# A change to a kernel

A Trainium2 kernel in Tile. Each change is traced through the code before it is run; then its result is given, and at the end why.

## The inputs

From the reference program:

~~~python
kernel_name = 'mk_recurrent_d1_jaxref_r2_0768df'
_drawn_inputs = setup_inputs
def setup_inputs(seed: int=0):
    np.random.seed(seed)
    _w = jnp.asarray
    def _L0_attn_setup():
        import jax, jax.numpy as jnp
        import numpy as np
        B, T, D, R = (8, 1024, 1024, 4)
        key = jax.random.key(seed)
        ks = jax.random.split(key, 9)
        u = jax.random.normal(ks[0], (B, T, D), dtype=jnp.float32)
        a = 3.0 + 0.2 * jax.random.uniform(ks[1], (D,), dtype=jnp.float32)
        b = 0.02 * jax.random.normal(ks[2], (D,), dtype=jnp.float32)
        c = 0.02 * jax.random.normal(ks[3], (D,), dtype=jnp.float32)
        d = 0.02 * jax.random.normal(ks[4], (D,), dtype=jnp.float32)
        gate_w = jax.random.normal(ks[5], (D, D), dtype=jnp.float32) / np.float32(np.sqrt(D))
        gate_b = jnp.zeros((D,), dtype=jnp.float32)
        d_lr_u = 0.02 * jax.random.normal(ks[6], (D, R), dtype=jnp.float32)
        d_lr_v = 0.02 * jax.random.normal(ks[7], (R, D), dtype=jnp.float32)
        return {'u': u, 'a': a, 'b': b, 'c': c, 'd': d, 'gate_w': gate_w, 'gate_b': gate_b, 'd_lr_u': d_lr_u, 'd_lr_v': d_lr_v}
    _L0_attn_in = _L0_attn_setup()
    def _L0_ffn_setup():
        import jax, jax.numpy as jnp
        import numpy as np
        TOP_K = 2
        key = jax.random.key(seed)
        ks = jax.random.split(key, 5)
        B, S, D, INTER, E = (4, 1024, 1024, 1024, 8)
        x = jax.random.normal(ks[0], (B, S, D), dtype=jnp.float32)
        w1 = jax.random.normal(ks[1], (INTER, D), dtype=jnp.float32) * (1.0 / np.sqrt(D))
        w3 = jax.random.normal(ks[2], (INTER, INTER), dtype=jnp.float32) * (1.0 / np.sqrt(INTER))
        w2 = jax.random.normal(ks[3], (D, INTER), dtype=jnp.float32) * (1.0 / np.sqrt(INTER))
        wr = jax.random.normal(ks[4], (E, D), dtype=jnp.float32) * (1.0 / np.sqrt(D))
        return {'x': x, 'w1': w1, 'w3': w3, 'w2': w2, 'wr': wr}
    _L0_ffn_in = _L0_ffn_setup()
    _d = {'L0_attn_u': _L0_attn_in['u'], 'L0_attn_a': _L0_attn_in['a'], 'L0_attn_b': _L0_attn_in['b'], 'L0_attn_c': _L0_attn_in['c'], 'L0_attn_d': _L0_attn_in['d'], 'L0_attn_gate_w': _L0_attn_in['gate_w'], 'L0_attn_gate_b': _L0_attn_in['gate_b'], 'L0_attn_d_lr_u': _L0_attn_in['d_lr_u'], 'L0_attn_d_lr_v': _L0_attn_in['d_lr_v'], 'L0_ffn_w1': _L0_ffn_in['w1'], 'L0_ffn_w3': _L0_ffn_in['w3'], 'L0_ffn_w2': _L0_ffn_in['w2'], 'L0_ffn_wr': _L0_ffn_in['wr']}
    _x0 = _d['L0_attn_u']
    _d['L0_attn_u'] = jax.random.normal(jax.random.fold_in(jax.random.key(seed), 1), (4, 1024, 1024), dtype=_x0.dtype)
    del _x0
    return _d
def setup_inputs(seed=0):
    import zlib
    import numpy as np
    out = dict(_drawn_inputs(seed))
    spreads = {'L0_attn_gate_b': (0.0, 0.8)}
    factors = {'L0_attn_a': 8.0,
     'L0_attn_b': 8.0,
     'L0_attn_c': 8.0,
     'L0_attn_gate_w': 4.385,
     'L0_attn_d_lr_u': 8.0,
     'L0_attn_d_lr_v': 8.0,
     'L0_ffn_w1': 7.842,
     'L0_ffn_w3': 2.955,
     'L0_ffn_wr': 8.0}
    for name, (base, spread) in spreads.items():
        noise = np.random.default_rng([zlib.crc32(name.encode()), seed]).standard_normal(out[name].shape)
        drawn = base * np.exp(spread * noise) if base else spread * noise
        out[name] = jnp.asarray(drawn.astype(out[name].dtype))
    for name, factor in factors.items():
        out[name] = (out[name] * factor).astype(out[name].dtype)
    return out
~~~

## The kernel

This version passes the check below.

~~~python
import heapq
from collections import deque
from contextlib import ExitStack
import concourse.bass as bass
import concourse.tile as tile
from concourse import mybir
from concourse.masks import make_identity
from concourse._compat import with_exitstack
F32 = mybir.dt.float32
I32 = mybir.dt.int32
U32 = mybir.dt.uint32
AF = mybir.ActivationFunctionType
ALU = mybir.AluOpType
AX = mybir.AxisListType
P = 128
Q = 256
SB = 4 * Q
@with_exitstack
def kernel_body(
    ctx: ExitStack,
    tc: tile.TileContext,
    x: bass.AP,
    xT: bass.AP,
    vecs: bass.AP,
    gw: bass.AP,
    lr_u: bass.AP,
    lr_v: bass.AP,
    w1: bass.AP,
    w3: bass.AP,
    w2: bass.AP,
    wr: bass.AP,
    out: bass.AP,
    T: int,
):
    NTOK, D = x.shape
    KD = D // P
    CG = wr.shape[2]
    E = 8
    R = lr_u.shape[2]
    NS = NTOK // SB
    H = 512
    NT = SB // P
    EPS = 1e-5
    HB = ((0, 0), (0, 1), (1, 0), (1, 1))
    class Pinned:
        def __init__(self, engine):
            self.engine = engine
        def __getattr__(self, name):
            f = getattr(self.engine, name)
            def call(*args, **kwargs):
                r = f(*args, **kwargs)
                tc.keep_in_program_order(r)
                return r
            return call
    nc = tc.nc
    pe, dve, act, pool, sync = (
        Pinned(e) for e in (nc.tensor, nc.vector, nc.scalar, nc.gpsimd, nc.sync)
    )
    const = ctx.enter_context(tc.tile_pool(name="const", bufs=1))
    sp = ctx.enter_context(tc.tile_pool(name="sp", bufs=1))
    cp = ctx.enter_context(tc.tile_pool(name="cp", bufs=2))
    dramp = ctx.enter_context(tc.tile_pool(name="dramp", bufs=1, space=bass.MemoryType.DRAM))
    ps_x = ctx.enter_context(tc.tile_pool(name="ps_x", bufs=2, space=bass.MemoryType.PSUM))
    ps_z = ctx.enter_context(tc.tile_pool(name="ps_z", bufs=2, space=bass.MemoryType.PSUM))
    ps_y = ctx.enter_context(tc.tile_pool(name="ps_y", bufs=1, space=bass.MemoryType.PSUM))
    ps_sm = ctx.enter_context(tc.tile_pool(name="ps_sm", bufs=1, space=bass.MemoryType.PSUM))
    ps_acc = ctx.enter_context(tc.tile_pool(name="ps_acc", bufs=1, space=bass.MemoryType.PSUM))
    class Held:
        def __init__(self, home, uses):
            self.home, self.uses = home, uses
            self.tile = home.popleft()
        def __getitem__(self, key):
            return self.tile[key]
        def drop(self):
            assert self.uses > 0
            self.uses -= 1
            if self.uses == 0:
                self.home.append(self.tile)
    NB, NQ = 21, 14
    blocks = deque(
        const.tile([P, 4, 2 * Q], F32, tag=f"b{i}", name=f"b{i}") for i in range(NB)
    )
    quarters = deque(
        const.tile([P, 2 * Q], F32, tag=f"q{i}", name=f"q{i}") for i in range(NQ)
    )
    def block(uses=1):
        return Held(blocks, uses)
    def quarter(uses=1):
        return Held(quarters, uses)
    ident = const.tile([P, P], F32, tag="ident", name="ident")
    make_identity(nc, ident)
    ones = const.tile([P, P], F32, tag="ones", name="ones")
    pool.memset(ones, 1.0)
    sel = const.tile([P, E], F32, tag="sel", name="sel")
    ids_i = const.tile([P, E], I32, tag="ids_i", name="ids_i")
    nc.gpsimd.iota(ids_i, pattern=[[1, E]], base=0, channel_multiplier=0)
    ids = const.tile([P, E], F32, tag="ids", name="ids")
    wr_sb = const.tile([P, KD, CG], F32, tag="wr", name="wr_sb")
    vec_sb = const.tile([P, 5, KD], F32, tag="vec", name="vec_sb")
    lru_sb = const.tile([P, KD, R], F32, tag="lru", name="lru_sb")
    usum = const.tile([P, KD, T // H], F32, tag="usum", name="usum")
    ug8 = const.tile([P, KD, E], F32, tag="ug8", name="ug8")
    y = const.tile([P, KD, E], F32, tag="y", name="y")
    acc = [ps_acc.tile([P, H], F32, tag=f"acc{n}", name=f"acc{n}") for n in range(2)]
    todo = []
    seq = [0]
    def at(place, f, *args):
        seq[0] += 1
        heapq.heappush(todo, (place, seq[0], f, args))
    def run_todo(place):
        while todo and todo[0][0] <= place:
            p, _, f, args = heapq.heappop(todo)
            g = f(*args)
            if hasattr(g, "__next__"):
                resume(p, g)
    def resume(p, g):
        step = next(g, None)
        if step is not None:
            at(p + step, resume, p + step, g)
    order = {"u": (1, 2, 5, 6, 7, 4, 3), "m": (1, 5, 6, 2, 7, 4, 3)}
    line = []
    for i in order["u"]:
        line += [("u", 0, i, i == 1), ("g", 0, i, i == 1)]
    line += [("m", 0, i, False) for i in order["m"]]
    for sb in range(1, NS):
        line += [("u", sb, i, False) for i in order["u"]]
        line += [("m", sb, i, False) for i in order["m"]]
    start = {}
    n = 0
    for kind, sb, i, plain in line:
        start[kind, sb, i] = n
        n += 8 if plain else 7
    END = n
    xn = {}
    gates = {}
    def load_xn(sb, I, J, uses):
        t = block(uses)
        sync.dma_start(t.tile, xT[sb, I, J])
        xn[sb, I, J] = t
    def scales(v, w):
        sd = sp.tile([P, w], F32, tag=f"sd{w}", name="sd")
        act.activation(sd, v, AF.Sqrt)
        r0 = sp.tile([P, w], F32, tag=f"r{w}", name="r0")
        dve.reciprocal(r0, sd)
        e = sp.tile([P, w], F32, tag=f"e{w}", name="e")
        dve.tensor_mul(e, r0, r0)
        dve.tensor_mul(e, e, v)
        dve.tensor_scalar(e, e, -0.5, 1.5, ALU.mult, ALU.add)
        return r0, e
    def part(t, a):
        return t[:, 2 * a : 2 * a + 2, :].rearrange("p b (k n) -> p (b k) n", n=Q)
    bc0 = {}
    def stats0(I, a, xb):
        mv = sp.tile([P, 2, 2], F32, tag="mv", name=f"mv_{I}{a}")
        for tt in range(2):
            xt = xb[:, 2 * tt : 2 * tt + 2, :]
            bn = sp.tile([P, 2, nc.vector.BN_STATS_DIM], F32, tag=f"bn{tt}", name=f"bn_{I}{a}{tt}")
            for n in range(2):
                dve.bn_stats(bn[:, n, :], xt[:, n, :])
            dve.bn_aggr(mv[:, tt, :], bn)
        xb.drop()
        v = sp.tile([P, 2], F32, tag="v2", name=f"v_{I}{a}")
        dve.tensor_scalar(v, mv[:, :, 1], EPS, None, ALU.add)
        dg = quarter()
        for tt in range(2):
            dve.tensor_scalar(
                dg[:, tt * P : (tt + 1) * P], ident, mv[:, tt, 0:1], None, ALU.mult
            )
        if I == 0:
            bc = acc[a].rearrange("p (s n) -> p s n", s=2)
        else:
            bc = ps_sm.tile([P, 2, Q], F32, tag="sm", name=f"bc_{I}{a}")
        pe.matmul(bc[:, 0, :], ones, dg[:, 0:Q], start=True, stop=True, skip_group_check=True)
        r0, e = scales(v, 2)
        dve.tensor_mul(e, e, r0)
        for tt in range(2):
            dve.tensor_scalar(
                dg[:, (2 + tt) * P : (3 + tt) * P], ident, e[:, tt : tt + 1], None, ALU.mult
            )
        pe.matmul(bc[:, 1, :], ones, dg[:, Q : 2 * Q], start=True, stop=True, skip_group_check=True)
        dg.drop()
        bc0[I, a] = bc
    def norm0(I, a, J):
        p = part(xn[0, I, J], a)
        bc = bc0[I, a]
        dve.tensor_tensor(p, p, bc[:, 0:1, :].to_broadcast([P, 4, Q]), ALU.subtract)
        dve.tensor_tensor(p, p, bc[:, 1:2, :].to_broadcast([P, 4, Q]), ALU.mult)
    def stats(sb, bcs):
        sums = sp.tile([P, NT], F32, tag="sums", name=f"sums_{sb}")
        sq = sp.tile([P, NT], F32, tag="sq", name=f"sq_{sb}")
        st = sp.tile([P, 2, NT], F32, tag="st", name=f"st_{sb}")
        xbs = []
        for n in range(NT // 2):
            xb = block()
            row = sb * SB + n * 2 * P
            sync.dma_start(
                xb.tile.rearrange("p (t h) d -> p t (h d)", t=2),
                x[row : row + 2 * P, :].rearrange("(t p) d -> p t d", p=P),
            )
            if n == 0:
                yield 4
            else:
                yield 1
            for tt in range(2):
                t = 2 * n + tt
                xt = xb[:, 2 * tt : 2 * tt + 2, :].rearrange("p h d -> p (h d)")
                act.activation(xt, xt, AF.Identity, accum_out=sums[:, t : t + 1])
                yield 0.5
                dve.tensor_scalar(
                    st[:, 0, t : t + 1], sums[:, t : t + 1], -1.0 / D, None, ALU.mult
                )
                yield 0.5
                act.activation(
                    xt, xt, AF.Square, bias=st[:, 0, t : t + 1], accum_out=sq[:, t : t + 1]
                )
                yield 1
            xb.drop()
        yield 1
        v = sp.tile([P, NT], F32, tag="v8", name=f"v_{sb}")
        dve.tensor_scalar(v, sq, 1.0 / D, EPS, ALU.mult, ALU.add)
        r0, e = scales(v, NT)
        yield 1
        dve.tensor_mul(st[:, 1, :], r0, e)
        ts = ps_sm.tile([2 * NT, P], F32, tag="sm", name=f"ts_{sb}")
        yield 1
        pe.transpose(ts, st.rearrange("p s t -> p (s t)"), ident)
        stT = sp.tile([2 * NT, P], F32, tag="stT", name=f"stT_{sb}")
        yield 1
        dve.tensor_copy(stT, ts)
        flat = dramp.tile([2 * NT, P], F32, tag=f"flat_{sb}", name=f"flat_{sb}")
        yield 0.5
        sync.dma_start(flat, stT)
        bc = block(16)
        sync.dma_start(
            bc.tile.rearrange("p (s h) n -> p s (h n)", s=2),
            flat.rearrange("(o s t) p -> o s (t p)", o=1, s=2).to_broadcast([P, 2, SB]),
        )
        bcs[sb] = bc
    def norm(sb, bcs):
        bc = bcs[sb]
        for I, J in HB:
            for a in range(2):
                p = part(xn[sb, I, J], a)
                m = bc[:, I : I + 1, a * Q : (a + 1) * Q].to_broadcast([P, 4, Q])
                r = bc[:, 2 + I : 3 + I, a * Q : (a + 1) * Q].to_broadcast([P, 4, Q])
                pool.tensor_tensor(p, p, m, ALU.add)
                bc.drop()
                yield 1.5
                dve.tensor_tensor(p, p, r, ALU.mult)
                bc.drop()
                yield 0.5
    def route(sb):
        plT = ps_sm.tile([P, Q], F32, tag="sm", name=f"plT_{sb}")
        for k in range(KD):
            J, b, kt = k // 4, k // 2 % 2, k % 2
            for g in range(4):
                I, a = g // 2, g % 2
                pe.matmul(
                    plT[g * CG : (g + 1) * CG, :],
                    wr_sb[:, k, :],
                    xn[sb, I, J][:, 2 * a + b, kt * Q : (kt + 1) * Q],
                    start=(k == 0),
                    stop=(k == KD - 1),
                )
            if k % 2:
                yield 1
        for IJ in HB:
            xn[(sb,) + IJ].drop()
        lgT = sp.tile([P, Q], F32, tag="lgT", name=f"lgT_{sb}")
        dve.tensor_copy(lgT, plT)
        yield 1
        pl = ps_sm.tile([P, 2, P], F32, tag="sm", name=f"pl_{sb}")
        for h in range(2):
            pe.transpose(pl[:, h, :], lgT[:, h * P : (h + 1) * P], ident)
        yield 1
        N8 = 8
        lg = sp.tile([P, N8, E], F32, tag="lg", name=f"lg_{sb}")
        for h in range(2):
            dve.tensor_copy(
                lg.rearrange("p (g h) e -> p g h e", h=2)[:, :, h, :],
                pl[:, h, :].rearrange("p (g e) -> p g e", e=CG)[:, :, 0:E],
            )
        mx = sp.tile([P, N8, 8], F32, tag="mx", name=f"mx_{sb}")
        ix = sp.tile([P, N8, 8], U32, tag="ix", name=f"ix_{sb}")
        for t in range(N8):
            dve.max(mx[:, t, :], lg[:, t, :])
            dve.max_index(ix[:, t, :], mx[:, t, :], lg[:, t, :])
            if t % 2:
                yield 1
        ixf = sp.tile([P, N8, 2], F32, tag="ixf", name=f"ixf_{sb}")
        dve.tensor_copy(ixf, ix[:, :, 0:2])
        df = sp.tile([P, N8], F32, tag="df", name=f"df_{sb}")
        dve.tensor_sub(df, mx[:, :, 0], mx[:, :, 1])
        yield 1
        g = sp.tile([P, 2, N8], F32, tag="g", name=f"g_{sb}")
        act.activation(g[:, 0, :], df, AF.Sigmoid)
        act.activation(g[:, 1, :], df, AF.Sigmoid, scale=-1.0)
        oh = sp.tile([P, 2, N8, E], F32, tag="oh", name=f"oh_{sb}")
        c = cp.tile([P, N8, CG], F32, tag="C", name=f"C_{sb}")
        pool.memset(c, 0.0)
        for j in range(2):
            dve.tensor_tensor(
                oh[:, j],
                ids.unsqueeze(1).to_broadcast([P, N8, E]),
                ixf[:, :, j : j + 1].to_broadcast([P, N8, E]),
                ALU.is_equal,
            )
            yield 1
            dve.tensor_mul(
                oh[:, j], oh[:, j], g[:, j, :].unsqueeze(2).to_broadcast([P, N8, E])
            )
            yield 1
        dve.tensor_add(c[:, :, 0:E], oh[:, 0], oh[:, 1])
        gates[sb] = c
    raw = {1: (0, 0), 2: (1, 0), 3: (1, 1)}
    weights = {"w1": w1, "gw": gw, "w3": w3}
    kept = {}
    op_t = {}
    op_ts = {}
    T_OF = ((1, 0, None), (3, None, 0), (3, 1, None), (2, None, 1))
    T_AT = (1, 2, 4, 6)
    def load_w(name, KN, uses):
        t = block(uses)
        sync.dma_start(t.tile, weights[name][KN])
        return t
    def t_sum(o, t, s, j):
        p, q, e = T_OF[j]
        pool.tensor_tensor(o.tile, t[:, p], t[:, q] if q is not None else s[e].tile, ALU.subtract)
    def keep_quarter(name, i, j, o):
        d = dramp.tile([P, 2 * Q], F32, tag=f"{name}_{i}_{j}", name=f"{name}_{i}_{j}")
        sync.dma_start(d, o.tile)
        kept[name, i, j] = d
        o.drop()
    def keep_block(name, i, t):
        d = dramp.tile([P, 4, 2 * Q], F32, tag=f"{name}_T{i}", name=f"{name}_T{i}")
        sync.dma_start(d, t.tile)
        kept[name, i] = d
        t.drop()
    def fresh_sums(kind, i, t, keep, lead):
        name = {"u": "w1", "g": "gw"}[kind]
        s = []
        place = start[kind, 0, i] - lead
        for j in range(4):
            o = quarter(1 + (j < 2) + keep)
            t_sum(o, t, s, j)
            s.append(o)
            if j in (1, 3):
                s[(j - 1) // 2 if j == 1 else 1].drop()
            op_ts[kind, 0, i, j] = o
            if keep:
                at(start[kind, 0, i] + 2 * T_AT[j], keep_quarter, name, i, j, o)
            if j < 3:
                yield (T_AT[j + 1] - T_AT[j]) * 2
        t.drop()
    def sub(eng, out, p, q, n=2):
        for h in range(0, 4, 4 // n):
            eng.tensor_tensor(
                out[:, h : h + 4 // n], p[:, h : h + 4 // n], q[:, h : h + 4 // n], ALU.subtract
            )
            yield 1
    def load_kept(kind, sb, i):
        name = {"u": "w1", "m": "w3"}[kind]
        t = block()
        sync.dma_start(t.tile, weights[name][raw[i]] if i in raw else kept[name, i])
        op_t[kind, sb, i] = t
    def load_kept_sum(kind, sb, i, j):
        o = quarter()
        sync.dma_start(o.tile, kept[{"u": "w1", "m": "w3"}[kind], i, j])
        op_ts[kind, sb, i, j] = o
    def first_weights(kind, name):
        keep = name == "w1"
        def S(i):
            return start[kind, 0, i]
        b = {}
        def load(key, KN, uses):
            b[key] = load_w(name, KN, uses)
        def one():
            op_t[kind, 0, 1] = b[1]
        def kept_sums_1():
            s = []
            for j in range(4):
                o = quarter(1 + (j < 2))
                t_sum(o, b[1], s, j)
                s.append(o)
                if j == 1:
                    s[0].drop()
                if j == 3:
                    s[1].drop()
                at(S(1) + 12 + 3 * j, keep_quarter, name, 1, j, o)
                yield 3
            b[1].drop()
        def two():
            op_t[kind, 0, 2] = b[2]
        def five():
            yield from sub(pool, b[5], b[5], b[1])
            b[1].drop()
            op_t[kind, 0, 5] = b[5]
            if keep:
                keep_block(name, 5, b[5])
        def six():
            yield from sub(dve, b[6], b[6], b[5])
            b[5].drop()
            op_t[kind, 0, 6] = b[6]
            if keep:
                keep_block(name, 6, b[6])
        def seven():
            yield from sub(pool, b[7], b[6], b[7])
            b[6].drop()
            op_t[kind, 0, 7] = b[7]
            if keep:
                keep_block(name, 7, b[7])
        def four():
            yield from sub(dve, b[4], b[4], b[6])
            b[6].drop()
            op_t[kind, 0, 4] = b[4]
            if keep:
                keep_block(name, 4, b[4])
        def three():
            op_t[kind, 0, 3] = b[3]
        off = 0 if kind == "u" else 1
        load(1, (0, 0), 2 + keep)
        one()
        if keep:
            at(S(1) + 2, kept_sums_1)
        at(-20 + off, lambda: load(2, (1, 0), 2))
        at(-19, two)
        at(-12 + off, lambda: load(5, (0, 1), 3 + keep))
        at(S(5) - 20, five)
        at(2 + off, lambda: load(6, (1, 1), 4 + keep))
        at(S(6) - 16, six)
        at(S(6) - 3 + off, lambda: load(7, (0, 0), 2 + keep))
        at(S(7) - 12, seven)
        at(S(6) + 3 + off, lambda: load(4, (1, 0), 2 + keep))
        at(S(7) - 4, four)
        at(S(3) - 14, lambda: load(3, (1, 1), 2))
        at(S(3) - 13, three)
        for i in order["u"][1:]:
            lead = 6
            at(S(i) + 2 - lead, lambda i=i: fresh_sums(kind, i, op_t[kind, 0, i], keep, lead))
    def prepare_w3(place, step):
        def sums(i, t):
            s = []
            for j in range(4):
                o = quarter(1 + (j < 2))
                t_sum(o, t, s, j)
                s.append(o)
                if j == 1:
                    s[0].drop()
                if j == 3:
                    s[1].drop()
                at(now[0] + 2, keep_quarter, "w3", i, j, o)
                now[0] += step
                yield step
            t.drop()
        def wait(p):
            now[0] += p
            return p
        def diff(out, p, q):
            for h in range(4):
                pool.tensor_tensor(out[:, h], p[:, h], q[:, h], ALU.subtract)
                yield wait(step)
        now = [place]
        b1 = load_w("w3", (0, 0), 2)
        t1 = load_w("w3", (0, 1), 3)
        yield wait(5)
        yield from sums(1, b1)
        yield from diff(t1, t1, b1)
        b1.drop()
        keep_block("w3", 5, t1)
        t2 = load_w("w3", (1, 1), 4)
        yield from sums(5, t1)
        yield from diff(t2, t2, t1)
        t1.drop()
        keep_block("w3", 6, t2)
        b2 = load_w("w3", (1, 0), 1)
        yield from sums(6, t2)
        t3 = load_w("w3", (0, 0), 2)
        yield from sums(2, b2)
        yield from diff(t3, t2, t3)
        t2.drop()
        keep_block("w3", 7, t3)
        t4 = load_w("w3", (1, 0), 2)
        yield from sums(7, t3)
        yield from diff(t4, t4, t2)
        t2.drop()
        keep_block("w3", 4, t4)
        b3 = load_w("w3", (1, 1), 1)
        yield from sums(4, t4)
        yield from sums(3, b3)
    S_OF = {
        1: (0, 0),
        2: (0, 1),
        4: (1, 1),
        5: "s1",
        6: "s2",
        3: "s4",
        7: "s3",
    }
    left = {}
    left_q = {}
    A_AT = (1, 2, 4, 5)
    def s1(kind, sb, n):
        a21, a22 = left[kind, sb, (1, 0)], left[kind, sb, (1, 1)]
        o = block(1 + n)
        for q in (3, 0, 1, 2):
            dve.tensor_tensor(o[:, q], a21[:, q], a22[:, q], ALU.add)
            if q == 0:
                yield 0.5
        a21.drop()
        a22.drop()
        left[kind, sb, "s1"] = o
    def s2(kind, sb, n):
        p, a11 = left[kind, sb, "s1"], left[kind, sb, (0, 0)]
        o = block(2 * n)
        for q in (2, 3, 0, 1):
            dve.tensor_tensor(o[:, q], p[:, q], a11[:, q], ALU.subtract)
            if q == 3:
                yield 0.5
        p.drop()
        a11.drop()
        left[kind, sb, "s2"] = o
    def s4(kind, sb, n):
        o, a12 = left[kind, sb, "s2"], left[kind, sb, (0, 1)]
        for h in (2, 0):
            dve.tensor_tensor(
                o[:, h : h + 2], a12[:, h : h + 2], o[:, h : h + 2], ALU.subtract
            )
            yield 1
        a12.drop()
        left[kind, sb, "s4"] = o
    def s3(kind, sb, n):
        a11, a21 = left[kind, sb, (0, 0)], left[kind, sb, (1, 0)]
        o = block(n)
        for h in (2, 0):
            dve.tensor_tensor(
                o[:, h : h + 2], a11[:, h : h + 2], a21[:, h : h + 2], ALU.subtract
            )
            yield 1
        a11.drop()
        a21.drop()
        left[kind, sb, "s3"] = o
    def left_sums(kind, sb, i, n):
        a = left[kind, sb, S_OF[i]]
        s = []
        for j in range(4):
            o = quarter(n + (1, 1, 0, 0)[j])
            if j == 0:
                pool.tensor_tensor(o.tile, a[:, 2], a[:, 3], ALU.add)
            elif j == 1:
                pool.tensor_tensor(o.tile, s[0].tile, a[:, 0], ALU.subtract)
                s[0].drop()
            elif j == 2:
                pool.tensor_tensor(o.tile, a[:, 0], a[:, 2], ALU.subtract)
            else:
                pool.tensor_tensor(o.tile, a[:, 1], s[1].tile, ALU.subtract)
                s[1].drop()
            s.append(o)
            left_q[kind, sb, i, j] = o
            if j < 3:
                yield 2 * (A_AT[j + 1] - A_AT[j])
    def small(ps, A, B, start, stop, rows_first):
        for mt in range(2):
            for kt in range(2):
                w, m = (A, B) if rows_first else (B, A)
                pe.matmul(
                    ps[:, mt * Q : (mt + 1) * Q],
                    w[:, kt * Q + mt * P : kt * Q + (mt + 1) * P],
                    m[:, kt * Q : (kt + 1) * Q],
                    start=(start and mt == 0 and kt == 0),
                    stop=(stop and mt == 1 and kt == 1),
                    skip_group_check=True,
                )
    tiles = {}
    class Half:
        def __init__(self, kind, sb, i, plain):
            self.kind, self.sb, self.i, self.plain = kind, sb, i, plain
            self.tag = f"{kind}{sb}_{i}"
            self.rows_first = kind == "m"
        def begin(self):
            kind, sb, i = self.kind, self.sb, self.i
            src = kind if kind != "g" else "u"
            self.A = left[src, sb, S_OF[i]]
            self.src = src
            self.t = op_t[kind, sb, i]
            self.X = ps_x.tile([P, 2 * Q], F32, tag="X", name=f"X_{self.tag}")
            self.Z = ps_z.tile([P, 2 * Q], F32, tag="Z", name=f"Z_{self.tag}")
            self.prev, self.dst = targets(kind, sb, i)
        def first(self, q, ps):
            if self.prev is None:
                act.copy(self.dst[:, q], ps)
            else:
                dve.tensor_add(self.dst[:, q], ps, self.prev[:, q])
            if self.plain:
                self.whole(q)
        def more(self, q, ps):
            dve.tensor_add(self.dst[:, q], ps, self.dst[:, q])
            self.whole(q)
        def whole(self, q):
            whole(self.kind, self.sb, self.i, q)
        def step(self, n):
            if n == 0:
                self.begin()
            A, t = self.A, self.t
            ts = [op_ts.get((self.kind, self.sb, self.i, j)) for j in range(4)]
            s = [left_q.get((self.src, self.sb, self.i, j)) for j in range(4)]
            def go(ps, a, b, start, stop):
                small(ps, a, b, start, stop, self.rows_first)
            if self.plain:
                q = n // 2
                ps = self.X if q % 2 == 0 else self.Z
                go(ps, A[:, q // 2 * 2 + n % 2], t[:, n % 2 * 2 + q % 2], n % 2 == 0, n % 2 == 1)
                if n % 2:
                    self.first(q, ps)
            elif n == 0:
                go(self.X, A[:, 0], t[:, 0], True, False)
                self.first(0, self.X)
            elif n == 1:
                go(self.Z, s[0].tile, ts[0].tile, True, False)
                self.first(3, self.Z)
                s[0].drop()
                ts[0].drop()
            elif n == 2:
                go(self.X, s[1].tile, ts[1].tile, False, False)
                self.first(1, self.X)
                s[1].drop()
                ts[1].drop()
            elif n == 3:
                Y = ps_y.tile([P, 2 * Q], F32, tag="Y", name=f"Y_{self.tag}")
                go(Y, A[:, 1], t[:, 2], True, True)
                self.more(0, Y)
            elif n == 4:
                go(self.X, s[2].tile, ts[2].tile, False, False)
                self.more(3, self.X)
                s[2].drop()
                ts[2].drop()
            elif n == 5:
                go(self.Z, s[3].tile, t[:, 3], False, True)
                self.more(1, self.Z)
                s[3].drop()
            elif n == 6:
                go(self.X, A[:, 3], ts[3].tile, False, True)
                self.first(2, self.X)
                self.whole(2)
                ts[3].drop()
            if n == (7 if self.plain else 6):
                self.A.drop()
                t.drop()
    def targets(kind, sb, i):
        T = tiles
        k = (kind, sb)
        uses = {"u": {"c11": 3, "c12": 2, "c21": 2, "c22": 2}}.get(kind, {})
        def new(name):
            T[k + (name,)] = block(uses.get(name, 1))
            return T[k + (name,)]
        early2 = order["u" if kind == "g" else kind].index(2) < order[
            "u" if kind == "g" else kind
        ].index(6)
        if i == 1:
            return None, new("c21" if early2 else "c11")
        if i == 5:
            return None, new("c22")
        if i == 2:
            if early2:
                return T[k + ("c21",)], new("c11")
            return T[k + ("c11",)], T[k + ("c11",)]
        if i == 6:
            c12 = new("c12")
            if early2:
                return T[k + ("c21",)], T[k + ("c21",)]
            return T[k + ("c11",)], new("c21")
        if i == 3:
            return T[k + ("c12",)], T[k + ("c12",)]
        return T[k + ("c21",)], T[k + ("c21",)]
    def whole(kind, sb, i, q):
        k = (kind, sb)
        if i == 6:
            c12, c21, c22 = (tiles[k + (n,)] for n in ("c12", "c21", "c22"))
            dve.tensor_add(c12[:, q], c22[:, q], c21[:, q])
        elif i == 7:
            c21, c22 = (tiles[k + (n,)] for n in ("c21", "c22"))
            dve.tensor_add(c22[:, q], c22[:, q], c21[:, q])
            done(kind, sb, 1, 1, q, c22)
        elif i == 2:
            done(kind, sb, 0, 0, q, tiles[k + ("c11",)])
        elif i == 4:
            done(kind, sb, 1, 0, q, tiles[k + ("c21",)])
        elif i == 3:
            done(kind, sb, 0, 1, q, tiles[k + ("c12",)])
    here = [0]
    def done(kind, sb, I, J, q, c):
        if kind == "u":
            act.activation(c[:, q], c[:, q], AF.Silu)
            if q == 2:
                left["m", sb, (I, J)] = c
        elif kind == "m":
            act.activation(c[:, q], c[:, q], AF.Silu)
            if q == 2:
                at(here[0] + 3, scatter, sb, I, J, c)
        elif q == 2:
            at(here[0] + 1, gated, sb, I, J, c)
    def scatter(sb, I, J, c):
        for a in range(2):
            for mt in range(2):
                g = a * 2 + mt
                pe.matmul(
                    acc[J][g * CG : (g + 1) * CG, :],
                    gates[sb][:, I * 4 + g, :],
                    c[:, 2 * a : 2 * a + 2, mt * Q : (mt + 1) * Q],
                    start=(sb, I, J) in scattered_first,
                    stop=(sb, I, J) in scattered_last,
                )
        c.drop()
    scattered_first = ((0, 0, 0), (0, 1, 1))
    scattered_last = ((NS - 1, 1, 0), (NS - 1, 0, 1))
    def gated(sb, I, J, c):
        xb = xn[sb, I, J]
        for b in range(2):
            for mt in range(2):
                m = J * 4 + b * 2 + mt
                def piece(t):
                    return t.tile.rearrange("p (a b) (m n) -> p a b m n", b=2, n=Q)[:, :, b, mt, :]
                act.activation(piece(c), piece(c), AF.Sigmoid, bias=vec_sb[:, 4, m : m + 1])
                yield 1
                dve.scalar_tensor_tensor(
                    piece(c),
                    piece(c),
                    1.0,
                    piece(xb),
                    ALU.mult,
                    ALU.mult,
                    accum_out=usum[:, m, sb * 2 + I : sb * 2 + I + 1],
                )
                if sb == 0 and I == 0:
                    dve.tensor_copy(ug8[:, m, :], piece(c)[:, 0, 0:E])
                yield 0.5
        xb.drop()
        c.drop()
    def recurrence():
        av, bv, cv, dv = (vec_sb[:, i, :] for i in range(4))
        lrv = block()
        lrv_sb = lrv.tile.rearrange("p a n -> p (a n)")[0:R, 0:D]
        sync.dma_start(lrv_sb, lr_v)
        um = const.tile([P, KD], F32, tag="um", name="um")
        dve.tensor_reduce(um, usum, AX.X, ALU.add)
        dve.tensor_scalar(um, um, 1.0 / T, None, ALU.mult)
        yield 2
        pr = ps_sm.tile([R, 1], F32, tag="sm", name="pr")
        for k in range(KD):
            pe.matmul(pr, lru_sb[:, k, :], um[:, k : k + 1], start=(k == 0), stop=(k == KD - 1))
        yield 2
        rk = const.tile([R, 1], F32, tag="rk", name="rk")
        dve.tensor_copy(rk, pr)
        yield 2
        pd = ps_sm.tile([P, KD], F32, tag="sm", name="pd")
        for m in range(KD):
            pe.matmul(pd[:, m : m + 1], lrv_sb[:, m * P : (m + 1) * P], rk, start=True, stop=True)
        lrv.drop()
        yield 2
        deff = const.tile([P, KD], F32, tag="deff", name="deff")
        dve.scalar_tensor_tensor(deff, pd, 1.0 / max(1.0, float(R)), dv, ALU.mult, ALU.add)
        aa = const.tile([P, KD], F32, tag="aa", name="aa")
        act.activation(aa, av, AF.Tanh)
        yield 1
        first = const.tile([P, KD], F32, tag="first", name="first")
        dve.tensor_scalar(first, aa, 1e-6, None, ALU.max)
        dve.reciprocal(first, first)
        dve.tensor_mul(first, first, aa)
        def along(v):
            return v.unsqueeze(2).to_broadcast([P, KD, E])
        yield 1
        bu = const.tile([P, KD, E], F32, tag="bu", name="bu")
        dve.tensor_mul(bu, ug8, along(bv))
        dve.tensor_mul(bu[:, :, 0], bu[:, :, 0], first)
        yield 1
        aab = const.tile([P, KD, E], F32, tag="aab", name="aab")
        dve.tensor_copy(aab, along(aa))
        s = const.tile([P, KD, E], F32, tag="s", name="s")
        for k in range(KD):
            if k % 2 == 0:
                yield 1
            dve.tensor_tensor_scan(s[:, k, :], aab[:, k, :], bu[:, k, :], 0.0, ALU.mult, ALU.add)
        yield 1
        dve.tensor_mul(s, s, along(cv))
        yield 1
        dve.tensor_mul(y, ug8, along(deff))
        yield 1
        dve.tensor_add(y, y, s)
    x0 = {}
    def load_x0(I, a):
        xb = block()
        row = I * H + a * 2 * P
        sync.dma_start(
            xb.tile.rearrange("p (t h) d -> p t (h d)", t=2),
            x[row : row + 2 * P, :].rearrange("(t p) d -> p t d", p=P),
        )
        x0[I, a] = xb
    def consts():
        sync.dma_start(wr_sb, wr)
        sync.dma_start(vec_sb, vecs)
        sync.dma_start(lru_sb, lr_u)
        dve.tensor_reduce(
            sel, ident.rearrange("p (g e) -> p e g", e=CG)[:, 0:E, :], AX.X, ALU.add
        )
        dve.tensor_copy(ids, ids_i)
    def copy_rows(n):
        lo = max(n * 2 * P, E)
        sync.dma_start(out[lo : (n + 1) * 2 * P, :], x[lo : (n + 1) * 2 * P, :])
    USES = {(0, 0): 4, (0, 1): 3, (1, 0): 3, (1, 1): 3}
    G = {(0, 0): 2, (0, 1): 2, (1, 0): 1, (1, 1): 2}
    load_x0(0, 0)
    load_x0(0, 1)
    load_xn(0, 0, 0, USES[0, 0] + G[0, 0])
    first_weights("u", "w1")
    first_weights("g", "gw")
    at(-25, load_xn, 0, 0, 1, USES[0, 1] + G[0, 1])
    at(-18, load_x0, 1, 0)
    at(-17, load_x0, 1, 1)
    at(-16, load_xn, 0, 1, 0, USES[1, 0] + G[1, 0])
    at(-15, load_xn, 0, 1, 1, USES[1, 1] + G[1, 1])
    at(-10, lambda: stats0(0, 0, x0[0, 0]))
    at(-9, norm0, 0, 0, 0)
    at(-8, lambda: stats0(0, 1, x0[0, 1]))
    at(-7, norm0, 0, 1, 0)
    at(1, norm0, 0, 0, 1)
    at(3, norm0, 0, 1, 1)
    at(5, lambda: stats0(1, 0, x0[1, 0]))
    at(8, norm0, 1, 0, 0)
    at(10, norm0, 1, 0, 1)
    at(12, lambda: stats0(1, 1, x0[1, 1]))
    at(15, norm0, 1, 1, 0)
    at(17, norm0, 1, 1, 1)
    at(18, consts)
    for IJ in HB:
        at(0, lambda IJ=IJ: left.__setitem__(("u", 0, IJ), xn[(0,) + IJ]))
    halves = []
    for kind, sb, i, plain in line:
        h = Half(kind, sb, i, plain)
        halves.append(h)
        S = start[kind, sb, i]
        n = 2 if sb == 0 and kind == "u" else 1
        if kind != "g" and not plain:
            at(S + 2 - 8, left_sums, kind, sb, i, n)
        if kind == "m" or (kind == "u" and sb > 0):
            at(S - 10, load_kept, kind, sb, i)
            for j in range(4):
                at(S + 2 * T_AT[j] - 9, load_kept_sum, kind, sb, i, j)
    for sb in range(NS):
        n = 2 if sb == 0 else 1
        U = {i: start["u", sb, i] for i in range(1, 8)}
        at(U[5] - 12, s1, "u", sb, n)
        at(U[5] - 9, s2, "u", sb, n)
        at(U[7] - 10, s3, "u", sb, n)
        at(U[3] - 8.6, s4, "u", sb, n)
        at(U[5] - 4, route, sb)
        M = {i: start["m", sb, i] for i in range(1, 8)}
        at(M[5] - 8, s1, "m", sb, 1)
        at(M[5] - 4, s2, "m", sb, 1)
        at(M[7] - 12, s3, "m", sb, 1)
        at(M[3] - 12, s4, "m", sb, 1)
        for r in range(4):
            at(M[1] + 10 * r, copy_rows, 4 * sb + r)
        if sb + 1 < NS:
            bcs = {}
            at(M[1] + 1, stats, sb + 1, bcs)
            for k, (I, J) in enumerate(HB):
                at(M[1] + 16 + 3 * k, load_xn, sb + 1, I, J, USES[I, J])
            at(M[1] + 30, norm, sb + 1, bcs)
            for IJ in HB:
                at(
                    M[1] + 29,
                    lambda sb=sb, IJ=IJ: left.__setitem__(
                        ("u", sb + 1, IJ), xn[(sb + 1,) + IJ]
                    ),
                )
    at(start["m", 0, 1] + 12, recurrence)
    at(start["u", 0, 7] + 2, lambda: prepare_w3(start["u", 0, 7] + 2, 1.5))
    w2_sb = {}
    def load_w2(n, h):
        t = block()
        sync.dma_start(t.tile, w2[n, :, 4 * h : 4 * h + 4, :])
        w2_sb[n, h] = t
    for n in range(2):
        for h in range(2):
            at(END - 20 + 2 * n + h, load_w2, n, h)
    steps = sorted(
        (start[kind, sb, i] + 2 * n, k, n)
        for k, (kind, sb, i, plain) in enumerate(line)
        for n in range(8 if plain else 7)
    )
    for place, k, n in steps:
        here[0] = place
        run_todo(place)
        halves[k].step(n)
    end = block()
    y8 = end.tile.rearrange("p a n -> p (a n)")[0:E, 0:D]
    x8 = end.tile.rearrange("p a n -> p (a n)")[0:E, D : 2 * D]
    nc.sync.dma_start(x8, x[0:E, :])
    for q in range(KD // 4):
        ty = ps_sm.tile([E, 4, P], F32, tag="sm", name=f"ty_{q}")
        for j in range(4):
            nc.tensor.transpose(ty[:, j, :], y[:, 4 * q + j, :], ident)
        nc.vector.tensor_copy(y8[:, q * 4 * P : (q + 1) * 4 * P], ty.rearrange("e j p -> e (j p)"))
    run_todo(10**9)
    last = block()
    accs = last.tile.rearrange("p a n -> p (a n)")[:, 0:D]
    ppS = last.tile.rearrange("p a n -> p (a n)")[:, D : 2 * D]
    o8 = block().tile.rearrange("p a n -> p (a n)")[0:E, 0:D]
    nc.scalar.copy(accs[:, 0:H], acc[0])
    nc.vector.tensor_copy(accs[:, H : 2 * H], acc[1])
    accT = const.tile([P, KD, CG], F32, tag="accT", name="accT")
    nc.gpsimd.memset(accT, 0.0)
    ta = ps_x.tile([P, KD, E], F32, tag="X", name="ta")
    for k in range(KD):
        nc.tensor.matmul(ta[:, k, :], accs[:, k * P : (k + 1) * P], sel, start=True, stop=True)
    nc.vector.tensor_copy(accT[:, :, 0:E], ta)
    pp = [ps_z.tile([P, H], F32, tag="Z", name=f"pp{n}") for n in range(2)]
    for n in range(2):
        for k in range(2):
            for g in range(4):
                kk = 2 * g + k
                nc.tensor.matmul(
                    pp[n][g * CG : (g + 1) * CG, :],
                    accT[:, kk, :],
                    w2_sb[n, kk // 4][:, kk % 4, :],
                    start=(k == 0),
                    stop=(k == 1),
                )
    for n in range(2):
        cols = slice(n * H, (n + 1) * H)
        nc.vector.tensor_copy(ppS[:, cols], pp[n])
        ps = ps_x.tile([E, H], F32, tag="X", name=f"p2_{n}")
        nc.tensor.matmul(ps, sel, ppS[:, cols], start=True, stop=True)
        nc.scalar.activation(o8[:, cols], ps, AF.Silu)
        nc.vector.tensor_mul(o8[:, cols], o8[:, cols], y8[:, cols])
        nc.vector.tensor_add(o8[:, cols], o8[:, cols], x8[:, cols])
        nc.sync.dma_start(out[0:E, cols], o8[:, cols])
def kernel(
    L0_attn_u,
    L0_attn_a,
    L0_attn_b,
    L0_attn_c,
    L0_attn_d,
    L0_attn_gate_w,
    L0_attn_gate_b,
    L0_attn_d_lr_u,
    L0_attn_d_lr_v,
    L0_ffn_w1,
    L0_ffn_w3,
    L0_ffn_w2,
    L0_ffn_wr,
):
    import numpy as np
    import concourse.bacc as bacc
    from concourse.bass_utils import run_bass_kernel_spmd
    B, T, D = L0_attn_u.shape
    KD = D // P
    def contraction_first(w, cols):
        w = np.asarray(w)
        n = w.shape[0] // cols
        return np.ascontiguousarray(w.reshape(n, cols, w.shape[1] // P, P).transpose(0, 3, 2, 1))
    def blocks(w):
        w = np.asarray(w).reshape(2, 2, Q, 2, 2, 2, P)
        return np.ascontiguousarray(w.transpose(3, 0, 6, 4, 1, 5, 2)).reshape(2, 2, P, 4, 2 * Q)
    def token_blocks(x):
        x = np.asarray(x).reshape(-1, 2, 2, Q, 2, 2, 2, P)
        return np.ascontiguousarray(x.transpose(0, 1, 4, 7, 2, 5, 6, 3)).reshape(
            -1, 2, 2, P, 4, 2 * Q
        )
    vecs = [L0_attn_a, L0_attn_b, L0_attn_c, L0_attn_d, L0_attn_gate_b]
    R = L0_attn_d_lr_u.shape[1]
    arrays = {
        "x": np.ascontiguousarray(np.asarray(L0_attn_u).reshape(B * T, D)),
        "xT": token_blocks(L0_attn_u),
        "vecs": np.ascontiguousarray(
            np.stack([np.asarray(v).reshape(KD, P) for v in vecs]).transpose(2, 0, 1)
        ),
        "gw": blocks(L0_attn_gate_w),
        "lr_u": np.ascontiguousarray(
            np.asarray(L0_attn_d_lr_u).reshape(KD, P, R).transpose(1, 0, 2)
        ),
        "lr_v": np.ascontiguousarray(np.asarray(L0_attn_d_lr_v)),
        "w1": blocks(L0_ffn_w1),
        "w3": blocks(L0_ffn_w3),
        "w2": contraction_first(L0_ffn_w2, 512),
        "wr": np.pad(
            contraction_first(L0_ffn_wr, L0_ffn_wr.shape[0])[0], ((0, 0), (0, 0), (0, 24))
        ),
    }
    nc = bacc.Bacc("TRN2", target_bir_lowering=False, num_devices=1)
    args = {
        n: nc.dram_tensor(f"in_{n}", a.shape, mybir.dt.from_np(a.dtype), kind="ExternalInput").ap()
        for n, a in arrays.items()
    }
    out = nc.dram_tensor("out", (B * T, D), F32, kind="ExternalOutput").ap()
    with tile.TileContext(nc) as tc:
        kernel_body(tc, **args, out=out, T=T)
    r = run_bass_kernel_spmd(nc, [{f"in_{n}": a for n, a in arrays.items()}], core_ids=[0])
    return r.results[0]["out"].reshape(B, T, D)
~~~

## The check

Each version is built for the chip and then run in the instruction-level simulator with its race detector on. The run must end, and the outputs must be finite and agree with the reference within bounds. A version can fail by a data race, a semaphore race, a deadlock, NaN or inf, wrong values, a read of memory that it has not written, or a refusal by the build. The simulator fills memory that was never written with NaN and refuses most reads of bytes that still belong to an earlier tile. Tile gives a tile its slot at its first write; tiles of one tag take their slots in the order in which the code first writes them, while other ready work may be reordered; a deadlock over slots is found when the kernel is built.

## Change 1, to the kernel above

~~~diff
--- before.py
+++ after.py
@@ -150,7 +150,7 @@
     def part(t, a):
         return t[:, 2 * a : 2 * a + 2, :].rearrange("p b (k n) -> p (b k) n", n=Q)
     bc0 = {}
-    def stats0(I, a, xb):
+    def stats0(I, a, xb, lag):
         mv = sp.tile([P, 2, 2], F32, tag="mv", name=f"mv_{I}{a}")
         for tt in range(2):
             xt = xb[:, 2 * tt : 2 * tt + 2, :]
@@ -170,14 +170,22 @@
             bc = acc[a].rearrange("p (s n) -> p s n", s=2)
         else:
             bc = ps_sm.tile([P, 2, Q], F32, tag="sm", name=f"bc_{I}{a}")
-        pe.matmul(bc[:, 0, :], ones, dg[:, 0:Q], start=True, stop=True, skip_group_check=True)
         r0, e = scales(v, 2)
         dve.tensor_mul(e, e, r0)
         for tt in range(2):
             dve.tensor_scalar(
                 dg[:, (2 + tt) * P : (3 + tt) * P], ident, e[:, tt : tt + 1], None, ALU.mult
             )
-        pe.matmul(bc[:, 1, :], ones, dg[:, Q : 2 * Q], start=True, stop=True, skip_group_check=True)
+        yield lag
+        for s in range(2):
+            pe.matmul(
+                bc[:, s, :],
+                ones,
+                dg[:, s * Q : (s + 1) * Q],
+                start=True,
+                stop=True,
+                skip_group_check=True,
+            )
         dg.drop()
         bc0[I, a] = bc
     def norm0(I, a, J):
@@ -189,7 +197,6 @@
         sums = sp.tile([P, NT], F32, tag="sums", name=f"sums_{sb}")
         sq = sp.tile([P, NT], F32, tag="sq", name=f"sq_{sb}")
         st = sp.tile([P, 2, NT], F32, tag="st", name=f"st_{sb}")
-        xbs = []
         for n in range(NT // 2):
             xb = block()
             row = sb * SB + n * 2 * P
@@ -197,32 +204,15 @@
                 xb.tile.rearrange("p (t h) d -> p t (h d)", t=2),
                 x[row : row + 2 * P, :].rearrange("(t p) d -> p t d", p=P),
             )
-            if n == 0:
-                yield 4
-            else:
-                yield 1
-            for tt in range(2):
-                t = 2 * n + tt
-                xt = xb[:, 2 * tt : 2 * tt + 2, :].rearrange("p h d -> p (h d)")
-                act.activation(xt, xt, AF.Identity, accum_out=sums[:, t : t + 1])
-                yield 0.5
-                dve.tensor_scalar(
-                    st[:, 0, t : t + 1], sums[:, t : t + 1], -1.0 / D, None, ALU.mult
-                )
-                yield 0.5
-                act.activation(
-                    xt, xt, AF.Square, bias=st[:, 0, t : t + 1], accum_out=sq[:, t : t + 1]
-                )
-                yield 1
-            xb.drop()
-        yield 1
+            at(here[0] + 6, squares, xb, 2 * n, sums, sq, st)
+            yield 5
+        yield 9
         v = sp.tile([P, NT], F32, tag="v8", name=f"v_{sb}")
         dve.tensor_scalar(v, sq, 1.0 / D, EPS, ALU.mult, ALU.add)
         r0, e = scales(v, NT)
-        yield 1
         dve.tensor_mul(st[:, 1, :], r0, e)
         ts = ps_sm.tile([2 * NT, P], F32, tag="sm", name=f"ts_{sb}")
-        yield 1
+        yield 5
         pe.transpose(ts, st.rearrange("p s t -> p (s t)"), ident)
         stT = sp.tile([2 * NT, P], F32, tag="stT", name=f"stT_{sb}")
         yield 1
@@ -236,6 +226,26 @@
             flat.rearrange("(o s t) p -> o s (t p)", o=1, s=2).to_broadcast([P, 2, SB]),
         )
         bcs[sb] = bc
+    def squares(xb, t0, sums, sq, st):
+        xt = [xb[:, 2 * t : 2 * t + 2, :].rearrange("p h d -> p (h d)") for t in range(2)]
+        for t in range(2):
+            act.activation(xt[t], xt[t], AF.Identity, accum_out=sums[:, t0 + t : t0 + t + 1])
+            yield 1
+        yield 2
+        dve.tensor_scalar(
+            st[:, 0, t0 : t0 + 2], sums[:, t0 : t0 + 2], -1.0 / D, None, ALU.mult
+        )
+        yield 1
+        for t in range(2):
+            act.activation(
+                xt[t],
+                xt[t],
+                AF.Square,
+                bias=st[:, 0, t0 + t : t0 + t + 1],
+                accum_out=sq[:, t0 + t : t0 + t + 1],
+            )
+            yield 1
+        xb.drop()
     def norm(sb, bcs):
         bc = bcs[sb]
         for I, J in HB:
@@ -245,10 +255,11 @@
                 r = bc[:, 2 + I : 3 + I, a * Q : (a + 1) * Q].to_broadcast([P, 4, Q])
                 pool.tensor_tensor(p, p, m, ALU.add)
                 bc.drop()
-                yield 1.5
-                dve.tensor_tensor(p, p, r, ALU.mult)
-                bc.drop()
-                yield 0.5
+                at(here[0] + 4, scale, p, r, bc)
+                yield 2
+    def scale(p, r, bc):
+        dve.tensor_tensor(p, p, r, ALU.mult)
+        bc.drop()
     def route(sb):
         plT = ps_sm.tile([P, Q], F32, tag="sm", name=f"plT_{sb}")
         for k in range(KD):
@@ -695,7 +706,7 @@
         elif kind == "m":
             act.activation(c[:, q], c[:, q], AF.Silu)
             if q == 2:
-                at(here[0] + 3, scatter, sb, I, J, c)
+                at(here[0] + 6, scatter, sb, I, J, c)
         elif q == 2:
             at(here[0] + 1, gated, sb, I, J, c)
     def scatter(sb, I, J, c):
@@ -720,7 +731,7 @@
                 def piece(t):
                     return t.tile.rearrange("p (a b) (m n) -> p a b m n", b=2, n=Q)[:, :, b, mt, :]
                 act.activation(piece(c), piece(c), AF.Sigmoid, bias=vec_sb[:, 4, m : m + 1])
-                yield 1
+                yield 2
                 dve.scalar_tensor_tensor(
                     piece(c),
                     piece(c),
@@ -743,19 +754,19 @@
         um = const.tile([P, KD], F32, tag="um", name="um")
         dve.tensor_reduce(um, usum, AX.X, ALU.add)
         dve.tensor_scalar(um, um, 1.0 / T, None, ALU.mult)
-        yield 2
+        yield 4
         pr = ps_sm.tile([R, 1], F32, tag="sm", name="pr")
         for k in range(KD):
             pe.matmul(pr, lru_sb[:, k, :], um[:, k : k + 1], start=(k == 0), stop=(k == KD - 1))
-        yield 2
+        yield 3
         rk = const.tile([R, 1], F32, tag="rk", name="rk")
         dve.tensor_copy(rk, pr)
-        yield 2
+        yield 4
         pd = ps_sm.tile([P, KD], F32, tag="sm", name="pd")
         for m in range(KD):
             pe.matmul(pd[:, m : m + 1], lrv_sb[:, m * P : (m + 1) * P], rk, start=True, stop=True)
         lrv.drop()
-        yield 2
+        yield 3
         deff = const.tile([P, KD], F32, tag="deff", name="deff")
         dve.scalar_tensor_tensor(deff, pd, 1.0 / max(1.0, float(R)), dv, ALU.mult, ALU.add)
         aa = const.tile([P, KD], F32, tag="aa", name="aa")
@@ -817,17 +828,17 @@
     at(-17, load_x0, 1, 1)
     at(-16, load_xn, 0, 1, 0, USES[1, 0] + G[1, 0])
     at(-15, load_xn, 0, 1, 1, USES[1, 1] + G[1, 1])
-    at(-10, lambda: stats0(0, 0, x0[0, 0]))
+    at(-10, lambda: stats0(0, 0, x0[0, 0], 0))
     at(-9, norm0, 0, 0, 0)
-    at(-8, lambda: stats0(0, 1, x0[0, 1]))
+    at(-8, lambda: stats0(0, 1, x0[0, 1], 0))
     at(-7, norm0, 0, 1, 0)
     at(1, norm0, 0, 0, 1)
     at(3, norm0, 0, 1, 1)
-    at(5, lambda: stats0(1, 0, x0[1, 0]))
-    at(8, norm0, 1, 0, 0)
+    at(4, lambda: stats0(1, 0, x0[1, 0], 4))
+    at(8.5, norm0, 1, 0, 0)
     at(10, norm0, 1, 0, 1)
-    at(12, lambda: stats0(1, 1, x0[1, 1]))
-    at(15, norm0, 1, 1, 0)
+    at(11, lambda: stats0(1, 1, x0[1, 1], 4))
+    at(15.5, norm0, 1, 1, 0)
     at(17, norm0, 1, 1, 1)
     at(18, consts)
     for IJ in HB:
@@ -861,10 +872,10 @@
             at(M[1] + 10 * r, copy_rows, 4 * sb + r)
         if sb + 1 < NS:
             bcs = {}
-            at(M[1] + 1, stats, sb + 1, bcs)
+            at(M[1] - (9 if sb == 0 else 14), stats, sb + 1, bcs)
             for k, (I, J) in enumerate(HB):
-                at(M[1] + 16 + 3 * k, load_xn, sb + 1, I, J, USES[I, J])
-            at(M[1] + 30, norm, sb + 1, bcs)
+                at(M[1] + 18 + 3 * k, load_xn, sb + 1, I, J, USES[I, J])
+            at(M[1] + 28, norm, sb + 1, bcs)
             for IJ in HB:
                 at(
                     M[1] + 29,
@@ -872,7 +883,7 @@
                         ("u", sb + 1, IJ), xn[(sb + 1,) + IJ]
                     ),
                 )
-    at(start["m", 0, 1] + 12, recurrence)
+    at(start["m", 0, 1] + 29, recurrence)
     at(start["u", 0, 7] + 2, lambda: prepare_w3(start["u", 0, 7] + 2, 1.5))
     w2_sb = {}
     def load_w2(n, h):
~~~

### Trace

1. The hunks, in order.
 - `stats0` gains `lag` and becomes a generator; both `ones` matmuls move after `yield lag`. It touches quarter `dg`, `acc[a]` or PSUM tag `sm`.
 - `stats` loses `xbs` and hands each x block to `squares` at `here[0] + 6`. Its waits become 5 per load, then 9, then 5 before the transpose.
 - `squares` is new: two Identity sums, one two-column scale, two Square sums, then the drop.
 - `norm` defers its DVE multiply to `scale` at `here[0] + 4`.
 - `scatter` goes from +3 to +6; `gated` waits 2 instead of 1; `recurrence` waits 4, 3, 4, 3.
 - The `at` places of `stats0`, `norm0`, `stats`, `load_xn`, `norm` and `recurrence` move.

2. Clock. Superblock 0 starts: u1 0, g1 8, u2 16, g2 23, u5 30, g5 37, u6 44, g6 51, u7 58, g7 65, u4 72, g4 79, u3 86, g3 93, m1 M=100. Then m5 107, m6 114, m2 121, m7 128, m4 135, m3 142, and u1 of sb 1 at 149. Outside the plain halves, a start step of 7 with inner step 2 covers every integer, so `here[0]` equals an integer place when that place runs.

3. Does a `yield 0` get lost? `resume` tests `step is not None`, so 0 requeues at -10 with a new sequence number. The matmuls precede `norm0` at -9; likewise -8 before -7. With lag 4, matmuls run at 8 and 15 and `norm0` at 8.5 and 15.5. Both halves of `dg` are written before the yield. The second `start=True` in that bank clears bits only, as the Trainium skill's PSUM page states, so the first half's data stays for the DVE reads.

4. Does anything read token data before the moved norms? `s1` of u,0 runs at 30-12=18; the last `norm0` is at 17. `left_sums` for u2 starts at 10 and reads (0,1), normalised at 1 and 3. Closed.

5. `stats` for sb 1: p=91. Loads at 91, 96, 101, 106; `squares` starts at 97, 102, 107, 112. The last one: Identity 112, 113; scale 116; Square 117, 118; drop 119. `v` is computed at 91+20+9=120. All eight columns of `sq` and of `st[:, 0]` are issued earlier. The two-column scale at 116 follows both sums, and each Square reads its bias column afterwards. For sb≥2, p=M-14 and the same differences hold, so `v` is one place after the last drop.

6. Is `bcs` filled before `norm`? `ts` is transposed at 125, copied at 126, and `bc` filled at 126.5; `norm` begins at 128. With p=M-14 the fill is at M+21.5. `load_xn` runs at 118, 121, 124, 127, before `norm`'s adds at 128, 130, ..., 142.

7. Are the deferred multiplies in time? `scale` runs at 132, 134, ..., 146. Block (0,0) is complete at 134, and its first reader `left_sums` for u1 is at 143. Block (0,1) is complete at 138, read by u2 sums at 150. Blocks (1,0) and (1,1) are complete at 142 and 146; `s1` runs at 163-12=151. `bc` has 16 uses and 8+8 drops, the last at 146. Each add precedes its multiply by four places, on tracked tiles.

8. PSUM tag `sm`, one slot: does a later tile's first write precede an earlier tile's last reader? `bc_10` is written 8, last read 10; `bc_11` is written 15, last read 17; route starts at 26. `ts` is written 125 and read 126. Recurrence starts 129: `pr` written 133, read 136; `pd` written 140, read 143. Route of sb 1 starts at 163-4=159. No interleaving, hence no slot cycle. `ts` is made at 120 but takes its slot at 125, with no other `sm` write between.

9. Recurrence inputs. The last `gated` starts after g3 ends: 93+12+1=106. Its DVE writes come at 108, 110.5, 113, 115.5, and the drop at 116. The `usum` reduction at 129 follows; `ug8` is complete too.

10. Can `blocks.popleft()` find an empty deque? NB is 21, and stats blocks now live 91–104, 96–109, 101–114, 106–119.
 - At 97: xn01, xn10, s2 of u, four u outputs, two g outputs, two b3, three w3 blocks, two m operands, two stats blocks: 18.
 - u b3 leaves at 98, m's s1 enters at 99 and the m output at 100: 19. At 101 the third stats block makes 20, at worst before the w3 drop at that place.
 - 102 frees xn10 and g c21; 103 adds s2; 104 adds m6's operand and frees a stats block; 105 frees u's s2 and g b3; 106 adds the last stats block: 17. At 107 t4 and m's c22 make 19.
 - 111 gives 19 again; 112 to 114 free three and add two; 116 frees two and adds s3. At 118 it is at most 19. At 119 t2, s1, m5's operand and the last stats block leave.
 - 126.5 `bc`, 127 the fourth xn, 129 `lrv`: 18; the w3 block leaves at 131, m3's operand enters at 132: 18 again. At 133 two leave; the delayed scatter frees m c11 at 139.
 The maximum is 20 of 21.

11. Earlier, the longer `gated(0,0)` runs 36–46. At 44 the count is 17, at 49 at most 19 before the step frees s1 and g b5, at 60 again 19. Later superblocks have neither g blocks nor w3 preparation, which outweighs a start five places earlier. Closed.

12. Quarters: `dg` is held 4–8 and 11–15. Near 11 there are four kept sums, one left sum and `dg`: 6 of 14. Closed.

13. `scatter` order: (0,0), (1,1), (1,0), (0,1) each shift by the same 3, so the `start` matmuls stay first and the `stop` ones last. `gates` has two buffers and is set by route long before. The final scatter, (0,1), drains in `run_todo(10**9)` before `acc` is copied.

14. Small tiles in `sp`: `stats0` finishes with `e`, `v` and `mv` before its yield, and `sums`, `sq`, `st` of sb 1 are finished by 125 while the next stats starts at 198-14=184. In-place ACT passes keep their order on one pinned engine. Operands are the same kinds of SBUF accesses as before; widening the scale to two columns is legal on DVE.

15. Weighing: the riskiest change is block pressure from the overlapped statistics, closed by the count of 20 against `NB, NQ = 21, 14`. Next is the read of `sq` at 120, after the last Square at 118. No ordering, slot or value fault follows from the traced lines, so the forecast is a pass.

Verdict before the run: it passes the check (chance of passing: 91 in 100).

### Result

The version passed the check.

## Why change 1 passed

A near version deadlocked:

~~~text
DeadlockException: Deadlock detected!
Tile ts_1_1416 (needed by I-1476, InstMatmult from kernel.py::51) is waiting for a slot of tag 'sm' of pool 'ps_sm' (bufs=1); all of that tag's slots are held by pd_1448.
If the tiles on a line above must be live at the same time, raise bufs= for their tag or give some of them another tag.
  line 1006, in kernel: with tile.TileContext(nc) as tc:
~~~

From that version to this one:

~~~diff
--- before.py
+++ after.py
@@ -884,5 +884,5 @@
                     ),
                 )
-    at(start["m", 0, 1] + 12, recurrence)
+    at(start["m", 0, 1] + 29, recurrence)
     at(start["u", 0, 7] + 2, lambda: prepare_w3(start["u", 0, 7] + 2, 1.5))
     w2_sb = {}
~~~

Pool `ps_sm` has `bufs=1`, so tag `sm` has one slot, shared by `ts`, `pr`, `pd` and the route tiles. With `start["m", 0, 1]` at 100, `stats` for superblock 1 writes `ts` at 125 and copies it at 126.

In the near version `recurrence` begins at 112: `pr` is written at 116, `pd` at 123, and its reader `deff` comes at 126. The transpose into `ts` lands between them. The likely cycle follows from the pinned queues. The transpose waits for `pd` to be released by `deff`. On DVE, `deff` stands behind the `tensor_add` of the step at 125 (n = 2 of m2). That add needs a matmul standing behind the transpose on PE. The message names `ts_1_1416` waiting and `pd_1448` holding, but not this add.

The line `at(start["m", 0, 1] + 29, recurrence)` moves `pr` to 133–136 and `pd` to 140–143, after `ts` is read and before route at 159. The slot wait is stated by the message; the engine order comes from `Pinned` in the code.

On a chip. No chip run of this version is shown, and a pass in the simulator leaves that open.

The trace in hindsight. The forecast was right, and step 8 decided it: its places for `ts` (125, 126), `pr` (133, 136), `pd` (140, 143) and the next route (159) recount correctly, and it asks exactly the question that the near version fails. The block count of step 10 also recounts: 18 at 97, at worst 20 at 101, 17 at 106 and 19 at 107, within 21. The result settles that the build finds no slot deadlock and that neither deque runs empty.

To carry over. When a change moves delayed work that shares a one-slot PSUM tag under pinned engine orders, list each tile's first write and last read by place. Check that no other tile's write falls between them with a dependent matmul and evacuation in the gap.
